# A change to a kernel

A Trainium2 kernel in Tile for eight cores. Each change is traced through the code before it is run; then its result is given, and at the end why.

## The inputs

From the reference program:

~~~python
kernel_name = 'mk_adj_ffn_d2_adj_r2_089a06'
~~~

The reference program's inputs, by name, type and shape, before any split over the cores:

~~~text
x: bfloat16 [128, 128, 128]
adj: bfloat16 [128, 128]
L0_gnn_W: bfloat16 [128, 128]
L0_gnn_a: bfloat16 [256, 1]
L0_ffn_gate_w: bfloat16 [128, 16]
L0_ffn_gate_b: bfloat16 [16]
L0_ffn_w1: bfloat16 [16, 128, 256]
L0_ffn_w2: bfloat16 [16, 128, 256]
L0_ffn_w3: bfloat16 [16, 256, 128]
L1_gnn_w1_loop: bfloat16 [128, 128]
L1_gnn_w1_neigh: bfloat16 [128, 128]
L1_gnn_b1: bfloat16 [128]
L1_gnn_w2_loop: bfloat16 [128, 128]
L1_gnn_w2_neigh: bfloat16 [128, 128]
L1_gnn_b2: bfloat16 [128]
L1_ffn_weight: bfloat16 [1, 8, 128, 128]
L1_ffn_proj_w: bfloat16 [8, 128]
L1_ffn_proj_b: bfloat16 [8]
L1_ffn_scale: bfloat16 [1, 1, 128]
~~~

## The kernel

This version passes the check below.

~~~python
import concourse.bass as bass
import concourse.tile as tile
from concourse import mybir
F32 = mybir.dt.float32
F16 = mybir.dt.float16
BF = mybir.dt.bfloat16
I32 = mybir.dt.int32
U32 = mybir.dt.uint32
ALU = mybir.AluOpType
ACT = mybir.ActivationFunctionType
AX = mybir.AxisListType
PE = mybir.EngineType.PE
NB = 16
NG = 4
CW = 32
NT1 = 72
MT = 32
def input_shard_spec():
    return {"x": (("core_a", "core_b", "hbm"), None, None)}
def kernel(tc, ins, outs):
    nc = tc.nc
    out = outs[0]
    V, S, P, G, SY = nc.vector, nc.scalar, nc.tensor, nc.gpsimd, nc.sync
    xs_d = [nc.dram_tensor(f"xsort{h}", [NT1 * 128, 128], BF) for h in range(2)]
    ys_d = [nc.dram_tensor(f"ysort{h}", [NT1 * 128, 128], BF) for h in range(2)]
    x3_d = nc.dram_tensor("x3d", [2048, 128], F32)
    ps_d = nc.dram_tensor("posd", [2048], I32)
    mx_d = [nc.dram_tensor(f"mx{h}", [MT * 128, 128], F16) for h in range(2)]
    my_d = [nc.dram_tensor(f"my{h}", [MT * 128, 128], BF) for h in range(2)]
    with tc.sbuf_pool(name="const", bufs=1) as cp, \
            tc.sbuf_pool(name="big", bufs=1) as bp, \
            tc.sbuf_pool(name="work", bufs=2) as wp, \
            tc.psum_pool(name="ps", bufs=3) as pp, \
            tc.psum_pool(name="pt", bufs=1) as ptp, \
            tc.psum_pool(name="ex", bufs=3) as exp_, \
            tc.psum_pool(name="et", bufs=1) as etp, \
            tc.sbuf_pool(name="lp", bufs=1) as lp:
        def ps(shape, dt=F32, alt=False):
            n = "ex" if alt else "ps"
            return (exp_ if alt else pp).tile(shape, dt, name=n, tag=n)
        def pst(shape, dt=F16, alt=False):
            n = "et" if alt else "pt"
            return (etp if alt else ptp).tile(shape, dt, name=n, tag=n)
        ident16 = cp.tile([128, 128], F16, name="ident16")
        identb = cp.tile([128, 128], BF, name="identb")
        ident32 = cp.tile([128, 128], F32, name="ident32")
        ones_b = cp.tile([128, 128], BF, name="ones_b")
        tri = cp.tile([128, 128], BF, name="tri")
        G.memset(ident32[:], 0.0)
        G.affine_select(out=ident32[:], in_=ident32[:], compare_op=ALU.not_equal, fill=1.0, base=0,
                        pattern=[[-1, 128]], channel_multiplier=1)
        V.tensor_copy(ident16[:], ident32[:])
        V.tensor_copy(identb[:], ident32[:])
        G.memset(ones_b[:], 1.0)
        G.affine_select(out=tri[:], in_=ones_b[:], compare_op=ALU.is_gt, fill=0.0, base=0,
                        pattern=[[1, 128]], channel_multiplier=-1)
        ecol = cp.tile([128, 8, 16], F32, name="ecol")
        G.iota(ecol[:], pattern=[[0, 8], [1, 16]], base=0, channel_multiplier=0, allow_small_or_imprecise_dtypes=True)
        tie = cp.tile([128, 8, 16], F32, name="tie")
        V.tensor_scalar(tie[:], ecol[:], -(2.0 ** -22), None, ALU.mult)
        ones16 = cp.tile([128, 256], F32, name="ones16")
        G.memset(ones16[:], 1.0)
        iota = cp.tile([128, 256], F32, name="iota")
        G.iota(iota[:], pattern=[[1, 256]], base=0, channel_multiplier=0, allow_small_or_imprecise_dtypes=True)
        jidx = cp.tile([128, 1], F32, name="jidx")
        G.iota(jidx[:], pattern=[[1, 1]], base=0, channel_multiplier=1, allow_small_or_imprecise_dtypes=True)
        onesrow = cp.tile([1, 128], BF, name="onesrow")
        G.memset(onesrow[:], 1.0)
        xin = bp.tile([128, NB, 128], BF, name="xin")
        for g in range(NG):
            (SY if g % 2 == 0 else S).dma_start(xin[:, 4 * g:4 * g + 4, :], ins["x"][4 * g:4 * g + 4, :, :].rearrange("b n d -> n b d"))
        adj = cp.tile([128, 128], BF, name="adj")
        SY.dma_start(adj[:], ins["adj"][:, :])
        W0 = cp.tile([128, 128], BF, name="W0")
        S.dma_start(W0[:], ins["L0_gnn_W"][:, :])
        avec = cp.tile([128, 2], BF, name="avec")
        S.dma_start(avec[:], ins["L0_gnn_a"][:, :].rearrange("(k p) o -> p (k o)", k=2))
        stab = bp.tile([128, 256, 128], BF, name="stab")
        gw = cp.tile([128, 16], BF, name="gw")
        SY.dma_start(gw[:], ins["L0_ffn_gate_w"][:, :])
        gb = cp.tile([1, 16], BF, name="gb")
        SY.dma_start(gb[:], ins["L0_ffn_gate_b"][:].unsqueeze(0))
        g1l = cp.tile([128, 128], BF, name="g1l")
        g1n = cp.tile([128, 128], BF, name="g1n")
        g2w = cp.tile([128, 256], BF, name="g2w")
        g2h = cp.tile([128, 256], BF, name="g2h")
        b1 = cp.tile([128, 1], BF, name="b1")
        b1f = cp.tile([128, 1], F32, name="b1f")
        b2 = cp.tile([1, 128], BF, name="b2")
        b2h = cp.tile([1, 128], BF, name="b2h")
        SY.dma_start(g1l[:], ins["L1_gnn_w1_loop"][:, :])
        SY.dma_start(g1n[:], ins["L1_gnn_w1_neigh"][:, :])
        SY.dma_start(g2w[:, 0:128], ins["L1_gnn_w2_loop"][:, :])
        SY.dma_start(g2w[:, 128:256], ins["L1_gnn_w2_neigh"][:, :])
        SY.dma_start(b1[:], ins["L1_gnn_b1"][:].unsqueeze(1))
        SY.dma_start(b2[:], ins["L1_gnn_b2"][:].unsqueeze(0))
        V.tensor_copy(b1f[:], b1[:])
        V.tensor_scalar(g2h[:], g2w[:], 0.5, None, ALU.mult)
        V.tensor_scalar(b2h[:], b2[:], 0.5, None, ALU.mult)
        cbi = cp.tile([8, 256], I32, name="cbi")
        G.iota(cbi[:], pattern=[[1, 256]], base=0, channel_multiplier=0)
        prt = cp.tile([8, 1], I32, name="prt")
        G.iota(prt[:], pattern=[[1, 1]], base=0, channel_multiplier=1)
        V.tensor_tensor(cbi[:], cbi[:], prt[:, 0:1].broadcast_to([8, 256]), ALU.arith_shift_right)
        V.tensor_scalar(cbi[:], cbi[:], 1, None, ALU.bitwise_and)
        bits = cp.tile([8, 256], BF, name="bits")
        V.tensor_copy(bits[:], cbi[:])
        pw = cp.tile([8, 128], BF, name="pw")
        SY.dma_start(pw[:], ins["L1_ffn_proj_w"][:, :])
        pb = cp.tile([1, 8], BF, name="pb")
        SY.dma_start(pb[:], ins["L1_ffn_proj_b"][:].unsqueeze(0))
        scal = cp.tile([1, 128], BF, name="scal")
        SY.dma_start(scal[:], ins["L1_ffn_scale"][0])
        _p1p = tc.sbuf_pool(name="p1p", bufs=1, reuse_waits="tile")
        p1p = _p1p.__enter__()
        wall = p1p.tile([128, 16, 768], BF, name="wall")
        SY.dma_start(wall[:, :, 0:256], ins["L0_ffn_w1"][:].rearrange("e d h -> d e h"))
        SY.dma_start(wall[:, :, 256:512], ins["L0_ffn_w2"][:].rearrange("e d h -> d e h"))
        for k in range(2):
            SY.dma_start(wall[:, :, 512 + 128 * k:640 + 128 * k], ins["L0_ffn_w3"][:, k * 128:(k + 1) * 128, :].rearrange("e p o -> p e o"))
        wf = wall[:].rearrange("p e f -> p (e f)")
        zero = cp.tile([128, 1024], BF, name="zero")
        V.memset(zero[:], 0.0)
        for h in range(2):
            for z in range(4):
                SY.dma_start(mx_d[h][z * 1024:(z + 1) * 1024, :].rearrange("(p a) f -> p (a f)", p=128), zero[:, 0:1024].bitcast(F16))
        t = pst([128, 128], BF)
        P.transpose(t[:, 0:8], pw[:], identb[0:8, 0:8])
        pwT = cp.tile([128, 8], BF, name="pwT")
        V.tensor_copy(pwT[:], t[:, 0:8])
        t = pst([128, 128], BF)
        P.transpose(t[:], adj[:], identb[:])
        adjT = cp.tile([128, 128], BF, name="adjT")
        V.tensor_copy(adjT[:], t[:])
        mneg = cp.tile([128, 4, 128], BF, name="mneg")
        for k in range(4):
            V.tensor_scalar(mneg[:, k, :], adj[:], 0.0, -1e30, ALU.is_equal, ALU.mult)
        t = pst([128, 128], BF)
        P.transpose(t[:], W0[:], identb[:])
        WT = cp.tile([128, 128], BF, name="WT")
        V.tensor_copy(WT[:], t[:])
        q = ps([128, 2])
        P.matmul(q[:], lhsT=WT[:], rhs=avec[:], start=True, stop=True)
        wa = cp.tile([128, 2], F32, name="wa")
        V.tensor_copy(wa[:], q[:])
        wa1 = cp.tile([128, 1], F16, name="wa1")
        V.tensor_copy(wa1[:], wa[:, 0:1])
        wa2r = cp.tile([128, 128], F16, name="wa2r")
        V.tensor_scalar(wa2r[:], ones_b[:], wa[:, 1:2], None, ALU.mult)
        q = ps([128, 128])
        P.matmul(q[:], lhsT=onesrow[:], rhs=scal[:], start=True, stop=True)
        scb = cp.tile([128, 128], F32, name="scb")
        V.tensor_copy(scb[:], q[:])
        x1 = bp.tile([128, NB, 128], F32, name="x1")
        def rsqrt(dst, var, n):
            ve = wp.tile([128, n], F32, name="ve", tag="ve", bufs=3)
            V.tensor_scalar(ve[:], var, 1e-5, None, ALU.add)
            sh = wp.tile([128, n], I32, name="sh", tag="sh", bufs=3)
            V.tensor_scalar(sh[:], ve[:].bitcast(I32), 1, None, ALU.arith_shift_right)
            yi = wp.tile([128, n], I32, name="yi", tag="yi", bufs=3)
            V.tensor_scalar(yi[:], sh[:], -1.0, float(0x5f3759df), ALU.mult, ALU.add)
            y = yi[:].bitcast(F32)
            for it in range(2):
                a = wp.tile([128, n], F32, name="na", tag="na", bufs=3)
                V.tensor_tensor(a[:], y, y, ALU.mult)
                V.scalar_tensor_tensor(a[:], a[:], -0.5, ve[:], ALU.mult, ALU.mult)
                o = dst if it == 1 else wp.tile([128, n], F32, name="ny", tag="ny", bufs=3)
                V.scalar_tensor_tensor(o[:], a[:], 1.5, y, ALU.add, ALU.mult)
                y = o[:]
        def layernorm(src, dst, mv, rstd):
            for k in range(4):
                st6 = wp.tile([128, 6], F32, name="st6", tag="st6", bufs=4)
                V.bn_stats(st6[:], src[:, k, :])
                V.bn_aggr(mv[:, k, :], st6[:])
            rsqrt(rstd, mv[:, :, 1], 4)
            for k in range(4):
                V.tensor_scalar(dst[:, k, :], src[:, k, :], mv[:, k, 0:1], rstd[:, k:k + 1], ALU.subtract, ALU.mult)
        def transp(src, dst, dt, idt, alt=False):
            t = pst([128, 4, 128], dt, alt)
            for k in range(4):
                P.transpose(t[:, k, :], src[:, k, :], idt[:])
            S.copy(dst[:], t[:])
        def signs():
            for o in range(64):
                if o % 16 == 0:
                    fw = lp.tile([8, 128, 32], BF, name="fw", bufs=2, offset=0)
                    SY.dma_start(fw[:], ins["L1_ffn_weight"][0][:, :, 2 * o:2 * o + 32])
                q = ps([128, 2, 256], alt=True)
                for k in range(2):
                    P.matmul(q[:, k, :], lhsT=fw[:, :, 2 * (o % 16) + k], rhs=bits[:], start=True, stop=True)
                S.activation(stab[:, :, 2 * o:2 * o + 2].rearrange("p c k -> p k c"), q[:], ACT.Sign)
        for g in range(NG):
            sl = slice(4 * g, 4 * g + 4)
            alt = g % 2 == 1
            xn = wp.tile([128, 4, 128], F16, name="xn")
            mv = wp.tile([128, 4, 2], F32, name="mv")
            rstd = wp.tile([128, 4], F32, name="rstd")
            layernorm(xin[:, sl, :], xn, mv, rstd)
            xnT = wp.tile([128, 4, 128], F16, name="xnT")
            transp(xn, xnT, F16, ident16, alt)
            wh = wp.tile([128, 4, 128], F16, name="wh")
            pw_ = ps([128, 4, 128], alt=alt)
            for k in range(4):
                P.matmul(pw_[:, k, :], lhsT=xnT[:, k, :], rhs=W0[:], start=True, stop=True)
            S.copy(wh[:], pw_[:])
            p1 = ps([128, 4], alt=alt)
            for k in range(4):
                P.matmul(p1[:, k:k + 1], lhsT=xnT[:, k, :], rhs=wa1[:], start=True, stop=True)
            pe = ps([128, 4, 128], alt=alt)
            P.matmul(pe[:].rearrange("p a b -> p (a b)"), lhsT=wa2r[:], rhs=xnT[:].rearrange("p a b -> p (a b)"), start=True, stop=False)
            P.matmul(pe[:].rearrange("p a b -> p (a b)"), lhsT=identb[:], rhs=mneg[:].rearrange("p a b -> p (a b)"), start=False, stop=True)
            s1 = wp.tile([128, 4], F32, name="s1")
            V.tensor_copy(s1[:], p1[:])
            m2 = wp.tile([128, 4], F32, name="m2")
            V.tensor_reduce(m2[:], pe[:], axis=AX.X, op=ALU.max)
            zm = wp.tile([128, 4], F32, name="zm")
            V.tensor_tensor(zm[:], s1[:], m2[:], ALU.add)
            nm = wp.tile([128, 4], F32, name="nm")
            V.scalar_tensor_tensor(nm[:], zm[:], 0.2, zm[:], ALU.mult, ALU.max)
            V.tensor_scalar(nm[:], nm[:], -1.0, None, ALU.mult)
            c1 = wp.tile([128, 4], F32, name="c1")
            V.tensor_tensor(c1[:], s1[:], nm[:], ALU.add)
            c2 = wp.tile([128, 4], F32, name="c2")
            V.scalar_tensor_tensor(c2[:], s1[:], 0.2, nm[:], ALU.mult, ALU.add)
            e1 = wp.tile([128, 4, 128], F16, name="e1")
            e2 = wp.tile([128, 4, 128], F16, name="e2")
            p = wp.tile([128, 4, 128], F16, name="p")
            rs = wp.tile([128, 4], F32, name="rs")
            for k in range(4):
                S.activation(e1[:, k, :], pe[:, k, :], ACT.Exp, bias=c1[:, k:k + 1], scale=1.0)
                S.activation(e2[:, k, :], pe[:, k, :], ACT.Exp, bias=c2[:, k:k + 1], scale=0.2)
            for k in range(4):
                V.scalar_tensor_tensor(p[:, k, :], e1[:, k, :], 1.0, e2[:, k, :], ALU.mult, ALU.max, accum_out=rs[:, k:k + 1])
            pT = wp.tile([128, 4, 128], F16, name="pT")
            transp(p, pT, F16, ident16, alt)
            ri = wp.tile([128, 4], F32, name="ri")
            V.reciprocal(ri[:], rs[:])
            po = ps([128, 4, 128], alt=alt)
            for k in range(4):
                P.matmul(po[:, k, :], lhsT=pT[:, k, :], rhs=wh[:, k, :], start=True, stop=True)
            for k in range(4):
                last = V.scalar_tensor_tensor(x1[:, 4 * g + k, :], po[:, k, :], ri[:, k:k + 1], xin[:, 4 * g + k, :], ALU.mult, ALU.add)
        for h in range(2):
            for z in range(9):
                f = SY.dma_start(xs_d[h][:, :].rearrange("(p a) f -> p (a f)", p=128)[:, z * 1024:(z + 1) * 1024], zero[:])
                tc.add_manual_dep(f.ins, last.ins.name, mybir.DependencyInfo(mybir.DependencyClass.Sync, mybir.DependencyReason.DATA),
                                  reason="not in the way of the first loads")
        def nonneg_ceil(dst, src, sub, w, sh, shape):
            a = wp.tile(shape, F32, name="cea", tag="cea")
            V.tensor_scalar(a[:], src, float(sub), 0.0, ALU.subtract, ALU.max)
            i = wp.tile(shape, I32, name="cei", tag="cei")
            V.tensor_scalar(i[:], a[:], float(w - 1), None, ALU.add)
            j = wp.tile(shape, I32, name="cej", tag="cej")
            V.tensor_scalar(j[:], i[:], sh, None, ALU.arith_shift_right)
            V.tensor_copy(dst[:], j[:])
        def bc3(ap):
            return ap.unsqueeze(2).broadcast_to([128, 8, 16])
        pos = [bp.tile([128, 2, 8], U32, name=f"pos{h}") for h in range(2)]
        pr = [bp.tile([128, 2, 8], F32, name=f"pr{h}") for h in range(2)]
        def route(h):
            xns = p1p.tile([128, 8, 128], F16, name="xns", tag="xns", bufs=2)
            pl = ps([128, 8, 16])
            for g in range(2):
                t0 = 8 * h + 4 * g
                mv = wp.tile([128, 4, 2], F32, name="mv")
                rstd = wp.tile([128, 4], F32, name="rstd")
                xn = xns[:, 4 * g:4 * g + 4, :]
                layernorm(x1[:, t0:t0 + 4, :], xn, mv, rstd)
                xnT = wp.tile([128, 4, 128], F16, name="xnT")
                transp(xn, xnT, F16, ident16)
                for k in range(4):
                    P.matmul(pl[:, 4 * g + k, :], lhsT=xnT[:, k, :], rhs=gw[:], start=True, stop=False)
                    P.matmul(pl[:, 4 * g + k, :], lhsT=onesrow[:], rhs=gb[:], start=False, stop=True)
            lg = p1p.tile([128, 8, 16], F32, name="lg", bufs=2)
            V.tensor_tensor(lg[:], pl[:], tie[:], ALU.add)
            mx = p1p.tile([128, 8, 8], F32, name="mx", bufs=2)
            for k in range(8):
                V.max(mx[:, k, :], lg[:, k, :])
            selm = p1p.tile([128, 8, 16], BF, name="selm", bufs=2)
            V.tensor_tensor(selm[:], lg[:], bc3(mx[:, :, 1]), ALU.is_ge)
            oh1 = p1p.tile([128, 8, 16], F32, name="oh1", bufs=2)
            V.tensor_tensor(oh1[:], lg[:], bc3(mx[:, :, 0]), ALU.is_ge)
            oh2 = p1p.tile([128, 8, 16], F32, name="oh2", bufs=2)
            V.tensor_tensor(oh2[:], selm[:], oh1[:], ALU.subtract)
            dv = wp.tile([128, 8], F32, name="dv")
            V.tensor_tensor(dv[:], mx[:, :, 0], mx[:, :, 1], ALU.subtract)
            th = wp.tile([128, 8], F32, name="th")
            S.activation(th[:], dv[:], ACT.Tanh, scale=0.5)
            V.tensor_scalar(pr[h][:, 0, :], th[:], 0.5, 0.5, ALU.mult, ALU.add)
            V.tensor_scalar(pr[h][:, 1, :], th[:], -0.5, 0.5, ALU.mult, ALU.add)
            rk = ps([128, 9, 16])
            for b in range(9):
                for b2 in range(b):
                    P.matmul(rk[:, b, :], lhsT=ones_b[:], rhs=selm[:, b2, :], start=(b2 == 0), stop=(b == 8 and b2 == 7))
                if b < 8:
                    P.matmul(rk[:, b, :], lhsT=tri[:], rhs=selm[:, b, :], start=(b == 0), stop=True)
            nbf = wp.tile([128, 16], F32, name="mnb")
            nonneg_ceil(nbf, rk[:, 8, :], 128, 128, 7, [128, 16])
            inc = wp.tile([128, 16], F32, name="minc")
            V.tensor_tensor_scan(inc[:], ones16[:, 0:16], nbf[:], 0.0, ALU.mult, ALU.add)
            de = wp.tile([128, 16], F32, name="mde")
            V.tensor_tensor(de[:], inc[:], nbf[:], ALU.subtract)
            V.tensor_tensor(de[:], de[:], ecol[:, 0, :], ALU.subtract)
            V.tensor_scalar(de[:], de[:], 128.0, float(15 * 128), ALU.mult, ALU.add)
            ge = p1p.tile([128, 8, 16], F32, name="mge", bufs=2)
            V.scalar_tensor_tensor(ge[:], rk[:, 0:8, :], 128.0, de[:].unsqueeze(1).broadcast_to([128, 8, 16]), ALU.is_ge, ALU.mult)
            V.scalar_tensor_tensor(ge[:], ecol[:], 128.0, ge[:], ALU.mult, ALU.add)
            V.tensor_tensor(ge[:], rk[:, 0:8, :], ge[:], ALU.add)
            for k, o in ((0, oh1), (1, oh2)):
                V.tensor_tensor(o[:], o[:], ge[:], ALU.mult)
                pf = wp.tile([128, 8], F32, name="pf")
                V.tensor_reduce(pf[:], o[:], axis=AX.X, op=ALU.add)
                si = wp.tile([128, 8], I32, name="si")
                V.tensor_scalar(si[:], pf[:], float(MT * 128 - 1), None, ALU.min)
                sj = wp.tile([128, 8], I32, name="sj")
                V.tensor_scalar(sj[:], si[:], 127, 5, ALU.bitwise_and, ALU.logical_shift_left)
                V.tensor_scalar(si[:], si[:], 7, None, ALU.logical_shift_right)
                V.tensor_tensor(pos[h][:, k, :], si[:], sj[:], ALU.add)
            sc = []
            for b in range(8):
                for k in range(2):
                    i = G.indirect_dma_start(out=mx_d[h][:, :], out_offset=bass.IndirectOffsetOnAxis(ap=pos[h][:, k, b:b + 1], axis=0),
                                             in_=xns[:, b, :], in_offset=None)
                    for j in sc:
                        tc.declare_no_dep(i.ins, j.ins, reason="distinct rows")
                    sc.append(i)
            bcx = wp.tile([16, 1], F32, name="bcx")
            jk = p1p.tile([16, 16], F32, name="jkx", bufs=2)
            V.tensor_scalar(jk[:], inc[0:16, :], jidx[0:16, 0:1], 0.0, ALU.is_le, ALU.add, accum_out=bcx[:])
            V.tensor_scalar(bcx[:], bcx[:], 15.0, 768.0, ALU.min, ALU.mult)
            qb = ps([1, 16])
            P.transpose(qb[:], bcx[:], ident32[0:16, 0:16])
            tab = bp.tile([1, 16], I32, name=f"tab{h}")
            V.tensor_copy(tab[:], qb[:])
            return tab
        def experts(h, tab):
            NT = 31
            xg = p1p.tile([128, MT, 128], F16, name="xg", tag="xg", bufs=1)
            mxv = mx_d[h][:, :].rearrange("(p t) f -> p t f", t=MT)
            myv = my_d[h][:, :].rearrange("(p t) f -> p t f", t=MT)
            SY.dma_start(xg[:, 0:16, :], mxv[:, 0:16, :])
            SY.dma_start(xg[:, 16:MT, :], mxv[:, 16:MT, :])
            vals = None
            for c in range(8):
                n = min(4, NT - 4 * c)
                t = pst([128, 4, 128], F16, alt=True)
                for k in range(n):
                    P.transpose(t[:, k, :], xg[:, 4 * c + k, :], ident16[:])
                xT = p1p.tile([128, 4, 128], F16, name="xT", tag="xT", bufs=2)
                V.tensor_copy(xT[:, 0:n, :], t[:, 0:n, :])
                if c >= 4:
                    _, vals = nc.values_load_multi_w_load_instructions(
                        tab[0:1, 4 * (c - 4):4 * (c - 4) + 4], engines=[PE], min_val=0, max_val=15 * 768,
                        skip_runtime_bounds_check_because="min() bounds the table")
                qy = ps([128, 4, 128], alt=True)
                for k in range(n):
                    base = (4 * c + k) * 768 if c < 4 else vals[k]
                    def wsl(off):
                        return wf[:, base + off:base + off + 128] if c < 4 else wf[:, bass.ds(base + off, 128)]
                    qh = ps([128, 4, 128], alt=True)
                    for m in range(4):
                        P.matmul(qh[:, m, :], lhsT=wsl(128 * m), rhs=xT[:, k, :], start=True, stop=True)
                    sil = p1p.tile([128, 2, 128], F32, name="sil", bufs=2)
                    S.activation(sil[:], qh[:, 0:2, :], ACT.Silu)
                    hid = p1p.tile([128, 2, 128], BF, name="hid", bufs=2)
                    V.tensor_tensor(hid[:], qh[:, 2:4, :], sil[:], ALU.mult)
                    for m in range(2):
                        P.matmul(qy[:, k, :], lhsT=hid[:, m, :], rhs=wsl(512 + 128 * m), start=(m == 0), stop=(m == 1))
                yv = p1p.tile([128, 4, 128], BF, name="myv", bufs=2)
                S.copy(yv[:, 0:n, :], qy[:, 0:n, :])
                SY.dma_start(myv[:, 4 * c:4 * c + n, :], yv[:, 0:n, :])
        def combine(h):
            for b in range(8):
                for k in range(2):
                    yg = p1p.tile([128, 128], BF, name="yg", tag="yg", bufs=6)
                    G.indirect_dma_start(out=yg[:], out_offset=None, in_=my_d[h][:, :],
                                         in_offset=bass.IndirectOffsetOnAxis(ap=pos[h][:, k, b:b + 1], axis=0))
                    V.scalar_tensor_tensor(x1[:, 8 * h + b, :], yg[:], pr[h][:, k, b:b + 1], x1[:, 8 * h + b, :], ALU.mult, ALU.add)
        mv4 = bp.tile([128, NB, 2], F32, name="mv4")
        codes = bp.tile([128, NB], F32, name="codes")
        x3 = x1
        oh = lp.tile([128, NB, 256], BF, name="oh", offset=16384)
        xsg = lp.tile([128, NB, 128], BF, name="xsg", offset=24576)
        ygt, mine = xsg, xin
        posi = bp.tile([128, NB], U32, name="posi")
        posg = bp.tile([128, NB], U32, name="posg")
        stf = stab[:].rearrange("p c o -> p (c o)")
        def gnn(g):
            sl = slice(4 * g, 4 * g + 4)
            xn = wp.tile([128, 4, 128], F16, name="xn")
            mv = wp.tile([128, 4, 2], F32, name="mv")
            rstd = wp.tile([128, 4], F32, name="rstd")
            layernorm(x1[:, sl, :], xn, mv, rstd)
            V.scalar_tensor_tensor(x1[:, sl, :].rearrange("p a b -> p (a b)"), xn[:].rearrange("p a b -> p (a b)"), 0.5,
                                   x1[:, sl, :].rearrange("p a b -> p (a b)"), ALU.mult, ALU.add)
            xnT = wp.tile([128, 4, 128], F16, name="xnT")
            transp(xn, xnT, F16, ident16)
            q1 = ps([128, 4, 128])
            for k in range(4):
                P.matmul(q1[:, k, :], lhsT=xnT[:, k, :], rhs=g1n[:], start=True, stop=True)
            n1 = wp.tile([128, 4, 128], BF, name="n1")
            S.copy(n1[:], q1[:])
            q2 = ps([128, 4, 128])
            for k in range(4):
                P.matmul(q2[:, k, :], lhsT=g1l[:], rhs=xnT[:, k, :], start=True, stop=False)
                P.matmul(q2[:, k, :], lhsT=n1[:, k, :], rhs=adjT[:], start=False, stop=True)
            h1 = wp.tile([128, 4, 128], BF, name="h1")
            S.activation(h1[:], q2[:], ACT.Relu, bias=b1f[:], scale=1.0)
            q3 = ps([128, 4, 128])
            for k in range(4):
                P.matmul(q3[:, k, :], lhsT=h1[:, k, :], rhs=g2h[:, 128:256], start=True, stop=True)
            n2 = wp.tile([128, 4, 128], BF, name="n2")
            S.copy(n2[:], q3[:])
            q4 = ps([128, 4, 128])
            for k in range(4):
                P.matmul(q4[:, k, :], lhsT=h1[:, k, :], rhs=g2h[:, 0:128], start=True, stop=False)
                P.matmul(q4[:, k, :], lhsT=onesrow[:], rhs=b2h[:], start=False, stop=False)
                P.matmul(q4[:, k, :], lhsT=adjT[:], rhs=n2[:, k, :], start=False, stop=True)
            V.scalar_tensor_tensor(x1[:, sl, :].rearrange("p a b -> p (a b)"), q4[:].rearrange("p a b -> p (a b)"), 0.0,
                                   x1[:, sl, :].rearrange("p a b -> p (a b)"), ALU.max, ALU.add)
            xn = wp.tile([128, 4, 128], F16, name="xn")
            rstd = wp.tile([128, 4], F32, name="rstd")
            layernorm(x1[:, sl, :], xn, mv4[:, sl, :], rstd)
            xnT = wp.tile([128, 4, 128], F16, name="xnT")
            transp(xn, xnT, F16, ident16)
            for k in range(4):
                V.tensor_scalar(mv4[:, 4 * g + k, 1:2], mv4[:, 4 * g + k, 0:1], -1.0, None, ALU.mult)
                S.activation(xsg[:, 4 * g + k, :], x1[:, 4 * g + k, :], ACT.Sign, bias=mv4[:, 4 * g + k, 1:2], scale=1.0)
            pz = ps([128, 4, 8])
            for k in range(4):
                P.matmul(pz[:, k, :], lhsT=xnT[:, k, :], rhs=pwT[:], start=True, stop=False)
                P.matmul(pz[:, k, :], lhsT=onesrow[:], rhs=pb[:], start=False, stop=True)
            gt = wp.tile([128, 4, 8], F32, name="gt")
            for e in range(8):
                V.tensor_scalar(gt[:, :, e], pz[:, :, e], 0.0, float(1 << e), ALU.is_gt, ALU.mult)
            V.tensor_reduce(codes[:, sl], gt[:], axis=AX.X, op=ALU.add)
            SY.dma_start(x3_d[512 * g:512 * g + 512, :].rearrange("(b n) d -> n b d", n=128), x1[:, sl, :])
            SY.dma_start(x3[:, sl, :], x3_d[512 * g:512 * g + 512, :].rearrange("(p k) d -> p k d", k=4))
        def sort(h):
            for b in range(8 * h, 8 * h + 8):
                V.tensor_scalar(oh[:, b, :], iota[:], codes[:, b:b + 1], None, ALU.is_equal)
            qc = ps([128, 256])
            for b in range(8):
                P.matmul(qc[:], lhsT=ones_b[:], rhs=oh[:, 8 * h + b, :], start=(b == 0), stop=(b == 7))
            nbf = wp.tile([128, 256], F32, name="nbf", bufs=1)
            nonneg_ceil(nbf, qc[:], CW, CW, 5, [128, 256])
            incl = wp.tile([128, 256], F32, name="incl", bufs=1)
            V.tensor_tensor_scan(incl[:], ones16[:], nbf[:], 0.0, ALU.mult, ALU.add)
            exb = wp.tile([1, 256], BF, name="exb")
            V.scalar_tensor_tensor(exb[:], incl[0:1, :], 1.0, nbf[0:1, :], ALU.mult, ALU.subtract)
            ex4 = wp.tile([1, 256], BF, name="ex4")
            V.tensor_scalar(ex4[:], exb[:], 4096.0, None, ALU.mult)
            rnk = wp.tile([128, 8], F32, name="rnk")
            for b in range(8):
                qp = ps([128, 256])
                P.matmul(qp[:], lhsT=tri[:], rhs=oh[:, 8 * h + b, :], start=True, stop=False)
                for b2 in range(b):
                    P.matmul(qp[:], lhsT=ones_b[:], rhs=oh[:, 8 * h + b2, :], start=False, stop=False)
                P.matmul(qp[:], lhsT=onesrow[:], rhs=ex4[:], start=False, stop=True)
                jk = wp.tile([128, 256], BF, name="jk")
                V.scalar_tensor_tensor(jk[:], qp[:], 1.0, oh[:, 8 * h + b, :], ALU.mult, ALU.mult, accum_out=rnk[:, b:b + 1])
            sl = slice(8 * h, 8 * h + 8)
            def ti(nm):
                return wp.tile([128, 8], I32, name=nm)
            vi, rb, ef, ci, qi = ti("vi"), ti("rb"), ti("ef"), ti("ci"), ti("qi")
            V.tensor_copy(vi[:], rnk[:])
            V.tensor_scalar(rb[:], vi[:], 5, 127, ALU.logical_shift_right, ALU.bitwise_and)
            V.tensor_scalar(ef[:], vi[:], 12, None, ALU.logical_shift_right)
            V.tensor_scalar(vi[:], vi[:], 31, None, ALU.bitwise_and)
            V.tensor_tensor(ef[:], ef[:], rb[:], ALU.add)
            V.scalar_tensor_tensor(ef[:], ef[:], 255.0, codes[:, sl], ALU.add, ALU.subtract)
            V.scalar_tensor_tensor(ef[:], rb[:], 1.0, ef[:], ALU.is_ge, ALU.mult)
            V.tensor_tensor(ci[:], ef[:], codes[:, sl], ALU.add)
            V.tensor_scalar(qi[:], ci[:], 3, 5, ALU.bitwise_and, ALU.logical_shift_left)
            V.tensor_tensor(qi[:], qi[:], vi[:], ALU.add)
            V.tensor_scalar(ci[:], ci[:], 2, None, ALU.logical_shift_right)
            V.scalar_tensor_tensor(posi[:, sl], qi[:], float(NT1), ci[:], ALU.mult, ALU.add)
            for g in range(2 * h, 2 * h + 2):
                gs = slice(4 * g, 4 * g + 4)
                SY.dma_start(ps_d[512 * g:512 * g + 512].rearrange("(b n) -> n b", n=128), posi[:, gs].bitcast(I32))
                SY.dma_start(posg[:, gs].bitcast(I32), ps_d[512 * g:512 * g + 512].rearrange("(p k) -> p k", k=4))
            scat = []
            for b in range(8 * h, 8 * h + 8):
                i = G.indirect_dma_start(out=xs_d[h][:, :], out_offset=bass.IndirectOffsetOnAxis(ap=posi[:, b:b + 1], axis=0),
                                         in_=xsg[:, b, :], in_offset=None)
                for j in scat:
                    tc.declare_no_dep(i.ins, j.ins, reason="distinct rows")
                scat.append(i)
            bc = wp.tile([32, 1], F32, name="bc")
            jk = wp.tile([128, 256], BF, name="jk")
            V.tensor_scalar(jk[0:32, :], incl[0:32, :], jidx[0:32, 0:1], 0.0, ALU.is_le, ALU.add, accum_out=bc[:])
            V.tensor_scalar(bc[:], bc[:], 255.0, 128.0, ALU.min, ALU.mult)
            qb = ps([1, 32])
            P.transpose(qb[:], bc[:], ident32[0:32, 0:32])
            bcR = bp.tile([1, 32], I32, name=f"bcR{h}")
            V.tensor_copy(bcR[:], qb[:])
            return bcR
        def binary(h, bcR):
            xsv = xs_d[h][:, :].rearrange("(p t) f -> p t f", t=NT1)
            ysv = ys_d[h][:, :].rearrange("(p t) f -> p t f", t=NT1)
            for c in range(NT1 // 4):
                if c % 3 == 0:
                    xss = lp.tile([128, 12, 128], BF, name="xss", bufs=4, offset=0)
                    SY.dma_start(xss[:], xsv[:, 4 * c:4 * c + 12, :])
                alt = c % 2 == 1
                t = pst([128, 4, 128], BF, alt)
                for k in range(4):
                    P.transpose(t[:, k, :], xss[:, 4 * (c % 3) + k, :], identb[:])
                xst = wp.tile([128, 512], BF, name="xst", bufs=2)
                (V.tensor_copy if c % 2 == 0 else S.copy)(xst[:], t[:].rearrange("p a b -> p (a b)"))
                if c >= 16:
                    yo = lp.tile([32, 4, 4, 128], BF, name="yo", offset=12288)
                    for k in range(4):
                        py = ps([32, 4, 128], alt=k % 2 == 1)
                        j = 16 * (c - 16) + 4 * k
                        _, vals = nc.values_load_multi_w_load_instructions(
                            bcR[0:1, j:j + 4], engines=[PE], min_val=0, max_val=255 * 128,
                            skip_runtime_bounds_check_because="min() bounds the table")
                        for q in range(4):
                            b = 4 * k + q
                            P.matmul(py[:, q, :], lhsT=xst[:, CW * b:CW * b + CW], rhs=stf[:, bass.ds(vals[q], 128)], start=True, stop=True)
                        (S.copy if k % 2 == 0 else V.tensor_copy)(yo[:, k, :, :], py[:])
                    for q in range(4):
                        SY.dma_start(ysv[32 * q:32 * q + 32, 4 * c:4 * c + 4, :], yo[:, :, q, :])
                    continue
                py = ps([128, 4, 128], alt=alt)
                for k in range(4):
                    for q in range(4):
                        b = 4 * k + q
                        P.matmul(py[CW * q:CW * q + CW, k, :], lhsT=xst[:, CW * b:CW * b + CW], rhs=stab[:, 16 * c + b, :], start=True, stop=True,
                                 tile_position=(0, CW * q))
                yv = wp.tile([128, 4, 128], BF, name="yv")
                (S.copy if c % 2 == 0 else V.tensor_copy)(yv[:], py[:])
                SY.dma_start(ysv[:, 4 * c:4 * c + 4, :], yv[:])
            for b in range(8 * h, 8 * h + 8):
                G.indirect_dma_start(out=ygt[:, b, :], out_offset=None, in_=ys_d[h][:, :],
                                     in_offset=bass.IndirectOffsetOnAxis(ap=posg[:, b:b + 1], axis=0))
                tmp = wp.tile([128, 128], F32, name="tmp")
                V.tensor_tensor(tmp[:], ygt[:, b, :], scb[:], ALU.mult)
                V.tensor_tensor(mine[:, b, :], tmp[:], x3[:, b, :], ALU.add)
        def send(h, every):
            with tc.collective(replica_groups=[list(range(8))], shared_outs=[every[:]], sems=2) as cc:
                for g in range(2):
                    cc.remote_dma_broadcast_einops(every[:, g, :, :], mine[:, 8 * h + 4 * g:8 * h + 4 * g + 4, :].rearrange("p a b -> p (a b)"),
                                                   remote_sem=cc.sems[g], repeat="R p f -> S p R f")
                for g in range(2):
                    cc.wait_inc(cc.sems[g], 16, acquire=[every[:, g, :, :]])
            for g in range(2):
                SY.dma_start(
                    out[:, :, :].rearrange("(r g b) n d -> g r (b n d)", r=8, g=NG)[2 * h + g].rearrange("r (p f) -> p r f", p=128),
                    every[:, g, :, :])
        tabs = [route(0), route(1)]
        signs()
        experts(0, tabs[0])
        combine(0)
        experts(1, tabs[1])
        gnn(0)
        gnn(1)
        combine(1)
        _p1p.__exit__(None, None, None)
        _ep = tc.sbuf_pool(name="ep", bufs=1, reuse_waits="tile")
        ep = _ep.__enter__()
        every = [ep.tile([128, 2, 8, 512], BF, name=f"every{h}") for h in range(2)]
        bcR = sort(0)
        gnn(2)
        gnn(3)
        binary(0, bcR)
        send(0, every[0])
        bcR = sort(1)
        binary(1, bcR)
        send(1, every[1])
        _ep.__exit__(None, None, None)
~~~

## The check

Each version is built for the chip and then run in the instruction-level simulator with its race detector on. The run must end, and the outputs must be finite and agree with the reference within bounds. A version can fail by a data race, a semaphore race, a deadlock, NaN or inf, wrong values, a read of memory that it has not written, or a refusal by the build. The simulator fills memory that was never written with NaN and refuses most reads of bytes that still belong to an earlier tile. Tile gives a tile its slot at its first write; tiles of one tag take their slots in the order in which the code first writes them, while other ready work may be reordered; a deadlock over slots is found when the kernel is built. The race detector takes semaphore waits and drains, with what follows from them, as order. Queue order serves between TensorE's matmuls and transposes, except in the row-tile case below; on another engine it does not order a compute instruction's write after an earlier compute instruction's read, whatever the distance. It also counts as data races, when nothing orders them, two engines on one PSUM bank and 32-partition quadrant, reads included; two matmuls from different row tiles of one tiling mode into one bank and quadrant; and two Pool instructions in which different Q7 cores both read or both write the same 16 partitions, the cores being counted from each operand's start partition. A wait on an engine's compute instruction covers its earlier compute instructions. Most reads of SBUF or PSUM bytes last written under another tensor's name are refused, padding included.

## Change 1, to the kernel above

~~~diff
--- before.py
+++ after.py
@@ -173,8 +173,13 @@
                 V.bn_stats(st6[:], src[:, k, :])
                 V.bn_aggr(mv[:, k, :], st6[:])
             rsqrt(rstd, mv[:, :, 1], 4)
-            for k in range(4):
-                V.tensor_scalar(dst[:, k, :], src[:, k, :], mv[:, k, 0:1], rstd[:, k:k + 1], ALU.subtract, ALU.mult)
+            nmr = wp.tile([128, 4], F32, name="nmr", tag="nmr", bufs=3)
+            V.scalar_tensor_tensor(nmr[:], mv[:, :, 0], -1.0, rstd[:], ALU.mult, ALU.mult)
+            for k in range(4):
+                if k % 2 == 0:
+                    V.tensor_scalar(dst[:, k, :], src[:, k, :], mv[:, k, 0:1], rstd[:, k:k + 1], ALU.subtract, ALU.mult)
+                else:
+                    S.activation(dst[:, k, :], src[:, k, :], ACT.Identity, bias=nmr[:, k:k + 1], scale=rstd[:, k:k + 1])
         def transp(src, dst, dt, idt, alt=False):
             t = pst([128, 4, 128], dt, alt)
             for k in range(4):
@@ -198,7 +203,7 @@
             layernorm(xin[:, sl, :], xn, mv, rstd)
             xnT = wp.tile([128, 4, 128], F16, name="xnT")
             transp(xn, xnT, F16, ident16, alt)
-            wh = wp.tile([128, 4, 128], F16, name="wh")
+            wh = lp.tile([128, 4, 128], F16, name="wh", bufs=2, offset=16384)
             pw_ = ps([128, 4, 128], alt=alt)
             for k in range(4):
                 P.matmul(pw_[:, k, :], lhsT=xnT[:, k, :], rhs=W0[:], start=True, stop=True)
@@ -222,19 +227,20 @@
             V.tensor_tensor(c1[:], s1[:], nm[:], ALU.add)
             c2 = wp.tile([128, 4], F32, name="c2")
             V.scalar_tensor_tensor(c2[:], s1[:], 0.2, nm[:], ALU.mult, ALU.add)
-            e1 = wp.tile([128, 4, 128], F16, name="e1")
-            e2 = wp.tile([128, 4, 128], F16, name="e2")
-            p = wp.tile([128, 4, 128], F16, name="p")
-            rs = wp.tile([128, 4], F32, name="rs")
+            e1 = lp.tile([128, 4, 128], F16, name="e1", bufs=2, offset=18432)
+            e2 = lp.tile([128, 4, 128], F16, name="e2", bufs=2, offset=20480)
+            p = lp.tile([128, 4, 128], F16, name="p", bufs=2, offset=22528)
             for k in range(4):
                 S.activation(e1[:, k, :], pe[:, k, :], ACT.Exp, bias=c1[:, k:k + 1], scale=1.0)
                 S.activation(e2[:, k, :], pe[:, k, :], ACT.Exp, bias=c2[:, k:k + 1], scale=0.2)
-            for k in range(4):
-                V.scalar_tensor_tensor(p[:, k, :], e1[:, k, :], 1.0, e2[:, k, :], ALU.mult, ALU.max, accum_out=rs[:, k:k + 1])
-            pT = wp.tile([128, 4, 128], F16, name="pT")
+            G.tensor_tensor(p[:], e1[:], e2[:], ALU.max)
+            pT = lp.tile([128, 4, 128], F16, name="pT", bufs=2, offset=24576)
             transp(p, pT, F16, ident16, alt)
             ri = wp.tile([128, 4], F32, name="ri")
-            V.reciprocal(ri[:], rs[:])
+            prs = ps([128, 4], alt=alt)
+            for k in range(4):
+                P.matmul(prs[:, k:k + 1], lhsT=pT[:, k, :], rhs=ones_b[:, 0:1], start=True, stop=True)
+            V.reciprocal(ri[:], prs[:])
             po = ps([128, 4, 128], alt=alt)
             for k in range(4):
                 P.matmul(po[:, k, :], lhsT=pT[:, k, :], rhs=wh[:, k, :], start=True, stop=True)
@@ -340,32 +346,38 @@
             myv = my_d[h][:, :].rearrange("(p t) f -> p t f", t=MT)
             SY.dma_start(xg[:, 0:16, :], mxv[:, 0:16, :])
             SY.dma_start(xg[:, 16:MT, :], mxv[:, 16:MT, :])
-            vals = None
+            vals = []
+            for c in range(4):
+                n = min(4, 15 - 4 * c)
+                _, v = nc.values_load_multi_w_load_instructions(
+                    tab[0:1, 4 * c:4 * c + n], engines=[mybir.EngineType.SP], min_val=0, max_val=15 * 768,
+                    skip_runtime_bounds_check_because="min() bounds the table")
+                vals += v
             for c in range(8):
                 n = min(4, NT - 4 * c)
-                t = pst([128, 4, 128], F16, alt=True)
+                alt = h == 1 or c % 2 == 1
+                t = pst([128, 4, 128], F16, alt)
                 for k in range(n):
                     P.transpose(t[:, k, :], xg[:, 4 * c + k, :], ident16[:])
                 xT = p1p.tile([128, 4, 128], F16, name="xT", tag="xT", bufs=2)
                 V.tensor_copy(xT[:, 0:n, :], t[:, 0:n, :])
-                if c >= 4:
-                    _, vals = nc.values_load_multi_w_load_instructions(
-                        tab[0:1, 4 * (c - 4):4 * (c - 4) + 4], engines=[PE], min_val=0, max_val=15 * 768,
-                        skip_runtime_bounds_check_because="min() bounds the table")
-                qy = ps([128, 4, 128], alt=True)
+                qy = ps([128, 4, 128], alt=alt)
                 for k in range(n):
-                    base = (4 * c + k) * 768 if c < 4 else vals[k]
-                    def wsl(off):
-                        return wf[:, base + off:base + off + 128] if c < 4 else wf[:, bass.ds(base + off, 128)]
-                    qh = ps([128, 4, 128], alt=True)
+                    if c < 4:
+                        w = wall[:, 4 * c + k, :]
+                    else:
+                        stg = p1p.tile([128, 768], BF, name="stg", tag="stg", bufs=4)
+                        SY.dma_start(stg[:], wf[:, bass.ds(vals[4 * (c - 4) + k], 768)])
+                        w = stg[:]
+                    qh = ps([128, 4, 128], alt=alt)
                     for m in range(4):
-                        P.matmul(qh[:, m, :], lhsT=wsl(128 * m), rhs=xT[:, k, :], start=True, stop=True)
-                    sil = p1p.tile([128, 2, 128], F32, name="sil", bufs=2)
+                        P.matmul(qh[:, m, :], lhsT=w[:, 128 * m:128 * m + 128], rhs=xT[:, k, :], start=True, stop=True)
+                    sil = p1p.tile([128, 2, 128], F32, name="sil", bufs=3)
                     S.activation(sil[:], qh[:, 0:2, :], ACT.Silu)
-                    hid = p1p.tile([128, 2, 128], BF, name="hid", bufs=2)
+                    hid = p1p.tile([128, 2, 128], BF, name="hid", bufs=3)
                     V.tensor_tensor(hid[:], qh[:, 2:4, :], sil[:], ALU.mult)
                     for m in range(2):
-                        P.matmul(qy[:, k, :], lhsT=hid[:, m, :], rhs=wsl(512 + 128 * m), start=(m == 0), stop=(m == 1))
+                        P.matmul(qy[:, k, :], lhsT=hid[:, m, :], rhs=w[:, 512 + 128 * m:640 + 128 * m], start=(m == 0), stop=(m == 1))
                 yv = p1p.tile([128, 4, 128], BF, name="myv", bufs=2)
                 S.copy(yv[:, 0:n, :], qy[:, 0:n, :])
                 SY.dma_start(myv[:, 4 * c:4 * c + n, :], yv[:, 0:n, :])
@@ -502,7 +514,7 @@
                 if c % 3 == 0:
                     xss = lp.tile([128, 12, 128], BF, name="xss", bufs=4, offset=0)
                     SY.dma_start(xss[:], xsv[:, 4 * c:4 * c + 12, :])
-                alt = c % 2 == 1
+                alt = h == 0 or c % 2 == 1
                 t = pst([128, 4, 128], BF, alt)
                 for k in range(4):
                     P.transpose(t[:, k, :], xss[:, 4 * (c % 3) + k, :], identb[:])
@@ -511,7 +523,7 @@
                 if c >= 16:
                     yo = lp.tile([32, 4, 4, 128], BF, name="yo", offset=12288)
                     for k in range(4):
-                        py = ps([32, 4, 128], alt=k % 2 == 1)
+                        py = ps([32, 4, 128], alt=h == 0 or k % 2 == 1)
                         j = 16 * (c - 16) + 4 * k
                         _, vals = nc.values_load_multi_w_load_instructions(
                             bcR[0:1, j:j + 4], engines=[PE], min_val=0, max_val=255 * 128,
@@ -561,12 +573,12 @@
         _ep = tc.sbuf_pool(name="ep", bufs=1, reuse_waits="tile")
         ep = _ep.__enter__()
         every = [ep.tile([128, 2, 8, 512], BF, name=f"every{h}") for h in range(2)]
-        bcR = sort(0)
+        bcR0 = sort(0)
         gnn(2)
         gnn(3)
-        binary(0, bcR)
+        bcR1 = sort(1)
+        binary(0, bcR0)
         send(0, every[0])
-        bcR = sort(1)
-        binary(1, bcR)
+        binary(1, bcR1)
         send(1, every[1])
         _ep.__exit__(None, None, None)
~~~

### Trace

1. Hunks in order.
 - `layernorm`: new tile `nmr` (wp, 3 slots); odd k goes to ScalarE as Identity with pointer bias and scale.
 - Attention: `wh`, `e1`, `e2`, `p`, `pT` move from `wp` to `lp` at offsets 16384 to 24576. The max goes to GpSimd, and the row sums come from four matmuls into new PSUM tile `prs`; `rs` goes.
 - `experts`: 15 values are loaded on SP. Chunks alternate between the two PSUM pools for h=0. Dynamic weights are copied by DMA into `stg` (4 slots). `sil` and `hid` get 3 slots.
 - `binary`: h=0 uses only `ex`/`et`.
 - Tail: `sort(1)` moves ahead of `binary(0)`, with `bcR0` and `bcR1`.

2. `layernorm` arithmetic. `nmr` is (mean * -1) * rstd, both operands [128,4], the mean strided by 2. Odd k gives x*rstd - mean*rstd, equal to (x - mean)*rstd up to fp32 rounding. The Trainium skill gives ACTIVATE as func(scale*in + bias) with [128,1] pointer operands allowed. `nmr` is written whole before slices 1 and 3 are read. The third caller passes `mv4[:, sl, :]`, and `mv[:, :, 0]` works on it. Later `mv4[:, 4 * g + k, 1:2]` is overwritten; that is the variance, which the new code does not read. In `route`, `dst` is a view of `xns`, and `dst[:, k, :]` is a valid slice. VectorE writes k=0,2 and ScalarE k=1,3, disjoint columns in SBUF, and the transposes depend on both.

3. The `lp` overlay in bytes. Each moved tile is 4*128*2 = 1024 bytes, two slots 2048. So `wh` has 16384–18432, `e1` to 20480, `e2` to 22528, `p` to 24576, `pT` to 26624. None overlap one another. Below lies `fw`: 128*32*2 = 8192, two slots, 0–16384. It touches none of them.

4. Does the overlay meet `oh` (16*256*2 = 8192, so 16384–24576) or `xsg` (4096, so 24576–28672)? Yes, by address. In time, `oh` is first written in `sort(0)` and `xsg` first in `gnn(0)`. Both take their bytes at that write, although the `tile()` calls come earlier. The last readers of the attention tiles are the g=3 matmuls `lhsT=pT[:, k, :], rhs=wh[:, k, :]`, which feed `x1`, and hence `route`, `experts` and `gnn` only by data for those tokens. By data alone `gnn(0)` could be ready without group 3; the release of `pT` orders its write of `xsg`. Fixed-offset sharing under different tags already exists between `fw` and `xss`/`yo`, and Tile generates the release waits. No attention instruction waits on `gnn`, so no cycle arises.

5. Stale names: `oh[:, b, :]` is written for all 256 columns before its reads, b=0..7 in `sort(0)` and 8..15 in `sort(1)`. `xsg[:, 4 * g + k, :]` is written per 128 columns before the scatter. No bytes survive under `wh` or `pT` into a read.

6. `G.tensor_tensor(p[:], e1[:], e2[:], ALU.max)`: all operands are fp16 in SBUF at partition 0, so no PSUM rule is touched and core k keeps to its own 16 partitions. Both Exp activations write every k first. The max of two fp16 values is exact. Pool neighbours are the constants before and indirect DMAs later; none share these bytes.

7. Row sums: `prs[:, k]` = sum over j of pT[j, m], which is the sum of p[m, j]. Mixed fp16 by bf16 already occurs in `lhsT=xnT[:, k, :], rhs=W0[:]`. Each matmul starts and stops on its own column. `start=True` clears bits and not data, so columns 0–2 survive. VectorE reads fp32 PSUM.

8. PSUM slots for a group, three per tag: `pw_`, `p1`, `pe` fill them. `prs` and `po` can take the slots freed by `S.copy(wh[:], pw_[:])` and by the `s1` copy. Neither release waits on `prs`, so this runs.

9. Value loads in `experts`: c=0,1,2 load 4 each and c=3 loads 3, in all 15, tab indices 0..14 of 16. Use: c=4,k=0 reads vals[0]; c=5,k=3 reads vals[7]; c=7,k=2 (n=3) reads vals[14]. The largest offset is 15*768 = 11520, plus 768 is 12288 = 16*768, in bounds. The engine is SP and the consuming DMA is `SY`, which matches. Fifteen SP registers live at once is more than the former four; the Trainium skill does not say the limit, so nothing is claimed from it.

10. `stg`: the DMA writes all 768 columns, 1536 bytes, from `wf`. The w1/w2 slices 0..511 and w3 slices 512..767 sit as in `wall`. For c<4, `wall[:, 4 * c + k, :]` equals the old base (4c+k)*768. The read of `wf` at a register offset must follow the four `wall` loads; Tile tracks the tile.

11. Can the SP queue close a cycle through `stg`? The fifth `stg` load (c=5,k=0) waits for expert c=4,k=0's last matmul. That needs `hid` and `qy`, fed by `xg`, already loaded. The store of `yv` for c=4 does not precede that need. At c=6, `yv` needs the store of c=4, whose inputs are earlier in code. Every wait points to earlier code, and a schedule placing each instruction after its dependencies stays acyclic.

12. PSUM in `experts`: first writes run qh0, `qy`, qh1, qh2, qh3. With three slots, `qy` holds one and the `qh` share two from the free pool, in each tag. For h=0 even chunks use `ps`/`pt`, after `route` and before `gnn` in code order. For h=1 all use `ex`/`et`, as before. Each `t` fits a bank.

13. Space: `wp` loses 5 * 2048 = 10240 bytes plus `rs`, and gains `nmr` slots. `p1p` gains 6144 + 1024 + 512 = 7680. `lp` still ends at 28672. The total falls.

14. `sort(1)` ahead of `binary(0)`: it needs `codes` and `xsg` for b=8..15, given by `gnn(2)` and `gnn(3)`, which stand before it. `ygt` is `xsg`, yet `binary(0)` gathers into b=0..7, while the `sort(1)` scatter reads 8..15. `nbf` and `incl` have one slot; their readers from `sort(0)` end before. `bcR0`/`bcR1` are separate `bp` tiles, and `xs_d[1]` was zeroed long before. `x3` reloads for g=2,3 cover rows the first half does not use. The remote send of `mine[:, 0:8]` is untouched by this move.

15. `binary(0)` on `ex` only: `t` takes `et`, each `py` one of three `ex` slots. The matmuls with 32 output partitions keep row tile 0 and the column tiles they had, so the PE pattern is unaltered.

16. Weighing: arithmetic, indices, space and slot order all close. The riskiest new access is `xsg` and `oh` landing on the attention tiles' bytes, closed by slots taken at first write with releases at `po`'s matmuls. Next is the SP register load with the dynamic SBUF copy, bounded by `V.tensor_scalar(bcx[:], bcx[:], 15.0, 768.0, ALU.min, ALU.mult)`. The forecast is that the version will pass; the remaining doubt lies in SP registers and build rules not printed.

Verdict before the run: it passes the check (chance of passing: 77 in 100).

### Result

The version was refused by the build.

~~~text
AssertionError: tensor_tensor on nc.gpsimd: max with in0 dt.float16, in1 dt.float16 and out dt.float16 has no Pool-engine datapath: with a floating-point out the Pool engine runs only pow, or add, subtract and mult on floating-point inputs (neuron-cc: NCC_IBIR766 "the Pool engine only supports pow/add/subtract/mult for float TensorTensor", or NCC_IXCG966 / NCC_IXCG083 when in0 is a 32- or 64-bit integer); use nc.vector.tensor_tensor
~~~

## Trying a fix

The message names a `tensor_tensor` on `nc.gpsimd` with `max`, both inputs and the output float16. One printed line matches: `G.tensor_tensor(p[:], e1[:], e2[:], ALU.max)`, which the change put in place of the VectorE instruction. `e1`, `e2` and `p` are all F16. For a floating-point output the Pool engine's `tensor_tensor` has only pow, add, subtract and mult, so `max` is refused as soon as the attention code is built. Step 6 checked memory and value exactness, not the operation. The maximum must run on an engine that has it: VectorE, as the message advises. The row sums need no accumulator, since the four `prs` matmuls supply them, so one `V.tensor_tensor` suffices. No other printed Pool line is a `tensor_tensor`.

~~~diff
--- before.py
+++ after.py
@@ -234,5 +234,5 @@
                 S.activation(e1[:, k, :], pe[:, k, :], ACT.Exp, bias=c1[:, k:k + 1], scale=1.0)
                 S.activation(e2[:, k, :], pe[:, k, :], ACT.Exp, bias=c2[:, k:k + 1], scale=0.2)
-            G.tensor_tensor(p[:], e1[:], e2[:], ALU.max)
+            V.tensor_tensor(p[:], e1[:], e2[:], ALU.max)
             pT = lp.tile([128, 4, 128], F16, name="pT", bufs=2, offset=24576)
             transp(p, pT, F16, ident16, alt)
~~~

VectorE already took the maximum of these tiles, so the operation is accepted; operands, bytes and slots stay as they were, and the `lp` placement and `prs` sums remain. No new tile or queue wait arises that could close a cycle. The refusal came early in the build, so a later fault may be hidden: the fifteen SP values, the `stg` copy at a register offset, or the moved `sort(1)`. The version will likely pass. Chance of passing: 77 in 100.

The patched version passed the check.

The patched version passes: the build accepts the maximum on VectorE, and the rest of the change shows no fault in this check; it was not run on a chip. The patch cures the fault and adds no order. It gives up only the move of that maximum to GpSimd. The former `V.scalar_tensor_tensor` loop without its `accum_out` is another form on the same engine that the code shows, untested here.

## Why change 1 failed

An engine has to have the ALU operation for the dtypes in hand, whatever the operands' place and shape. For Pool's `tensor_tensor` that limit comes from the build's own message. Before the change the maximum was the second operation of `V.scalar_tensor_tensor(p[:, k, :], e1[:, k, :], 1.0, e2[:, k, :], ALU.mult, ALU.max, ...)` on VectorE, which protected it.

On a chip. The build refuses this version, so no program exists and nothing reaches a chip.

The trace in hindsight. Step 6 went wrong. It passed the line because the operands are "fp16 in SBUF at partition 0, so no PSUM rule is touched and core k keeps to its own 16 partitions", and because the max of two fp16 values is exact. It did not ask whether the engine runs that operation.

The printed code gave a hint. Before the change `G` issues only memset, affine_select, iota and indirect DMAs, while every `tensor_tensor` and every `ALU.max` goes through `V`. The changed line was thus the only Pool `tensor_tensor` in the kernel. The Trainium skill's GPSIMD page also sends "Elementwise add/mul/max on a tile" to VectorE, though the reason it gives is slowness. Such signs mark the line as a risk and do not prove a refusal.

Step 16 named the `lp` overlay and the SP register loads as the main risks instead. The patched version keeps both and passed the check.

To carry over. When a change moves an elementwise `tensor_tensor` from VectorE to GpSimd, check the ALU operation against what Pool runs for those dtypes, as well as the memory: with a floating-point output only pow, or add, subtract and mult on floating-point inputs, build, and max is refused.
